# DLRM/CIN tower: dense-layer accumulators moved to other PSUM banks, and the per-block diagonal scatter of later blocks moved from the scalar to the vector engine

A Trainium2 kernel in raw Bass, reviewed for correctness before it was run.

## The reference

~~~python
import numpy as np
import jax
import jax.numpy as jnp
def _softmax(x, axis=-1):
    return jax.nn.softmax(x, axis=axis)
def _gelu(x):
    return jax.nn.gelu(x, approximate=True)
def _silu(x):
    return jax.nn.silu(x)
def _sigmoid(x):
    return jax.nn.sigmoid(x)
def _layernorm(x, axis=-1, eps=1e-05):
    m = jnp.mean(x, axis=axis, keepdims=True)
    v = jnp.var(x, axis=axis, keepdims=True)
    return (x - m) / jnp.sqrt(v + eps)
def _scatter_add(tgt, idx, src, axis=0):
    return tgt.at[idx].add(src)
def _segment_sum(src, seg, n):
    return jax.ops.segment_sum(src, seg, n)
kernel_name = 'mk_dlrm_tower_d1_rec_r8_32f0d0'
def setup_inputs(seed: int=0):
    np.random.seed(seed)
    _w = jnp.asarray
    def _rec_inputs():
        import jax
        import jax.numpy as jnp
        _tk = jax.random.key(seed)
        dense_ctx = jax.random.normal(jax.random.fold_in(_tk, 190), (512, 16), jnp.float32)
        ids = jnp.stack([jax.random.randint(jax.random.fold_in(_tk, 200 + f), (512,), 0, v, jnp.int32) for f, v in enumerate([1250, 1250, 1000, 1000, 1000, 12500, 12500, 1250, 12500, 1000, 1000, 125000, 125000, 1250, 12500, 12500, 12500, 1000, 125000, 125000, 125000, 12500, 12500, 1000, 125000, 12500])], axis=1)
        tbl_0 = 0.05 * jax.random.normal(jax.random.fold_in(_tk, 500 + 0), (1250, 32), jnp.float32)
        tbl_1 = 0.05 * jax.random.normal(jax.random.fold_in(_tk, 500 + 1), (1250, 32), jnp.float32)
        tbl_2 = 0.05 * jax.random.normal(jax.random.fold_in(_tk, 500 + 2), (1000, 32), jnp.float32)
        tbl_3 = 0.05 * jax.random.normal(jax.random.fold_in(_tk, 500 + 3), (1000, 32), jnp.float32)
        tbl_4 = 0.05 * jax.random.normal(jax.random.fold_in(_tk, 500 + 4), (1000, 32), jnp.float32)
        tbl_5 = 0.05 * jax.random.normal(jax.random.fold_in(_tk, 500 + 5), (12500, 32), jnp.float32)
        tbl_6 = 0.05 * jax.random.normal(jax.random.fold_in(_tk, 500 + 6), (12500, 32), jnp.float32)
        tbl_7 = 0.05 * jax.random.normal(jax.random.fold_in(_tk, 500 + 7), (1250, 32), jnp.float32)
        tbl_8 = 0.05 * jax.random.normal(jax.random.fold_in(_tk, 500 + 8), (12500, 32), jnp.float32)
        tbl_9 = 0.05 * jax.random.normal(jax.random.fold_in(_tk, 500 + 9), (1000, 32), jnp.float32)
        tbl_10 = 0.05 * jax.random.normal(jax.random.fold_in(_tk, 500 + 10), (1000, 32), jnp.float32)
        tbl_11 = 0.05 * jax.random.normal(jax.random.fold_in(_tk, 500 + 11), (125000, 32), jnp.float32)
        tbl_12 = 0.05 * jax.random.normal(jax.random.fold_in(_tk, 500 + 12), (125000, 32), jnp.float32)
        tbl_13 = 0.05 * jax.random.normal(jax.random.fold_in(_tk, 500 + 13), (1250, 32), jnp.float32)
        tbl_14 = 0.05 * jax.random.normal(jax.random.fold_in(_tk, 500 + 14), (12500, 32), jnp.float32)
        tbl_15 = 0.05 * jax.random.normal(jax.random.fold_in(_tk, 500 + 15), (12500, 32), jnp.float32)
        tbl_16 = 0.05 * jax.random.normal(jax.random.fold_in(_tk, 500 + 16), (12500, 32), jnp.float32)
        tbl_17 = 0.05 * jax.random.normal(jax.random.fold_in(_tk, 500 + 17), (1000, 32), jnp.float32)
        tbl_18 = 0.05 * jax.random.normal(jax.random.fold_in(_tk, 500 + 18), (125000, 32), jnp.float32)
        tbl_19 = 0.05 * jax.random.normal(jax.random.fold_in(_tk, 500 + 19), (125000, 32), jnp.float32)
        tbl_20 = 0.05 * jax.random.normal(jax.random.fold_in(_tk, 500 + 20), (125000, 32), jnp.float32)
        tbl_21 = 0.05 * jax.random.normal(jax.random.fold_in(_tk, 500 + 21), (12500, 32), jnp.float32)
        tbl_22 = 0.05 * jax.random.normal(jax.random.fold_in(_tk, 500 + 22), (12500, 32), jnp.float32)
        tbl_23 = 0.05 * jax.random.normal(jax.random.fold_in(_tk, 500 + 23), (1000, 32), jnp.float32)
        tbl_24 = 0.05 * jax.random.normal(jax.random.fold_in(_tk, 500 + 24), (125000, 32), jnp.float32)
        tbl_25 = 0.05 * jax.random.normal(jax.random.fold_in(_tk, 500 + 25), (12500, 32), jnp.float32)
        _rk = jax.random.fold_in(_tk, 7)
        W_top1 = 0.0606339 * jax.random.normal(jax.random.fold_in(_tk, 801), (272, 512), jnp.float32)
        W_top2 = 0.0441942 * jax.random.normal(jax.random.fold_in(_tk, 802), (512, 256), jnp.float32)
        W_top3 = 0.0625 * jax.random.normal(jax.random.fold_in(_tk, 803), (256, 1), jnp.float32)
        b_top1 = jnp.zeros((512,), jnp.float32)
        b_top2 = jnp.zeros((256,), jnp.float32)
        return (dense_ctx, ids, tbl_0, tbl_1, tbl_2, tbl_3, tbl_4, tbl_5, tbl_6, tbl_7, tbl_8, tbl_9, tbl_10, tbl_11, tbl_12, tbl_13, tbl_14, tbl_15, tbl_16, tbl_17, tbl_18, tbl_19, tbl_20, tbl_21, tbl_22, tbl_23, tbl_24, tbl_25, W_top1, b_top1, W_top2, b_top2, W_top3)
    dense_ctx, ids, tbl_0, tbl_1, tbl_2, tbl_3, tbl_4, tbl_5, tbl_6, tbl_7, tbl_8, tbl_9, tbl_10, tbl_11, tbl_12, tbl_13, tbl_14, tbl_15, tbl_16, tbl_17, tbl_18, tbl_19, tbl_20, tbl_21, tbl_22, tbl_23, tbl_24, tbl_25, W_top1, b_top1, W_top2, b_top2, W_top3 = _rec_inputs()
    def _L0_rec_setup():
        import jax, jax.numpy as jnp
        import numpy as np
        M_FIELDS = 26
        H1 = 128
        H2 = 128
        BATCH = 256
        EMB_K = 32
        def _cin_layer(x_prev, x0, W, b):
            return jnp.einsum('bik,bjk,hij->bhk', x_prev, x0, W) + b[None, :, None]
        key = jax.random.key(seed)
        k0, k1, k2, k3, k4 = jax.random.split(key, 5)
        inputs = jax.random.normal(k0, (BATCH, M_FIELDS, EMB_K), dtype=jnp.float32)
        W1 = jax.random.normal(k1, (H1, M_FIELDS, M_FIELDS), dtype=jnp.float32) * 0.05
        b1 = jax.random.normal(k2, (H1,), dtype=jnp.float32) * 0.05
        W2 = jax.random.normal(k3, (H2, H1, M_FIELDS), dtype=jnp.float32) * 0.05
        b2 = jax.random.normal(k4, (H2,), dtype=jnp.float32) * 0.05
        return {'inputs': inputs, 'W1': W1, 'b1': b1, 'W2': W2, 'b2': b2}
    _L0_rec_all = _L0_rec_setup()
    _L0_rec_in = {k: v for k, v in _L0_rec_all.items() if k in ('W1', 'b1', 'W2', 'b2')}
    del _L0_rec_all
    return {'dense_ctx': dense_ctx, 'ids': ids, 'tbl_0': tbl_0, 'tbl_1': tbl_1, 'tbl_2': tbl_2, 'tbl_3': tbl_3, 'tbl_4': tbl_4, 'tbl_5': tbl_5, 'tbl_6': tbl_6, 'tbl_7': tbl_7, 'tbl_8': tbl_8, 'tbl_9': tbl_9, 'tbl_10': tbl_10, 'tbl_11': tbl_11, 'tbl_12': tbl_12, 'tbl_13': tbl_13, 'tbl_14': tbl_14, 'tbl_15': tbl_15, 'tbl_16': tbl_16, 'tbl_17': tbl_17, 'tbl_18': tbl_18, 'tbl_19': tbl_19, 'tbl_20': tbl_20, 'tbl_21': tbl_21, 'tbl_22': tbl_22, 'tbl_23': tbl_23, 'tbl_24': tbl_24, 'tbl_25': tbl_25, 'W_top1': W_top1, 'b_top1': b_top1, 'W_top2': W_top2, 'b_top2': b_top2, 'W_top3': W_top3, 'L0_rec_W1': _L0_rec_in['W1'], 'L0_rec_b1': _L0_rec_in['b1'], 'L0_rec_W2': _L0_rec_in['W2'], 'L0_rec_b2': _L0_rec_in['b2']}
def reference(dense_ctx, ids, tbl_0, tbl_1, tbl_2, tbl_3, tbl_4, tbl_5, tbl_6, tbl_7, tbl_8, tbl_9, tbl_10, tbl_11, tbl_12, tbl_13, tbl_14, tbl_15, tbl_16, tbl_17, tbl_18, tbl_19, tbl_20, tbl_21, tbl_22, tbl_23, tbl_24, tbl_25, W_top1, b_top1, W_top2, b_top2, W_top3, L0_rec_W1, L0_rec_b1, L0_rec_W2, L0_rec_b2):
    import jax
    import jax.numpy as jnp
    def _L0_rec_ref(inputs, W1, b1, W2, b2):
        import jax, jax.numpy as jnp
        import numpy as np
        M_FIELDS = 26
        H1 = 128
        H2 = 128
        BATCH = 256
        EMB_K = 32
        def _cin_layer(x_prev, x0, W, b):
            return jnp.einsum('bik,bjk,hij->bhk', x_prev, x0, W) + b[None, :, None]
        x1 = _cin_layer(inputs, inputs, W1, b1)
        x2 = _cin_layer(x1, inputs, W2, b2)
        res = jnp.concatenate([x1, x2], axis=1)
        return jnp.sum(res, axis=-1)
    e = jnp.stack([tbl_0[ids[:, 0]], tbl_1[ids[:, 1]], tbl_2[ids[:, 2]], tbl_3[ids[:, 3]], tbl_4[ids[:, 4]], tbl_5[ids[:, 5]], tbl_6[ids[:, 6]], tbl_7[ids[:, 7]], tbl_8[ids[:, 8]], tbl_9[ids[:, 9]], tbl_10[ids[:, 10]], tbl_11[ids[:, 11]], tbl_12[ids[:, 12]], tbl_13[ids[:, 13]], tbl_14[ids[:, 14]], tbl_15[ids[:, 15]], tbl_16[ids[:, 16]], tbl_17[ids[:, 17]], tbl_18[ids[:, 18]], tbl_19[ids[:, 19]], tbl_20[ids[:, 20]], tbl_21[ids[:, 21]], tbl_22[ids[:, 22]], tbl_23[ids[:, 23]], tbl_24[ids[:, 24]], tbl_25[ids[:, 25]]], axis=1)
    z = _L0_rec_ref(e, L0_rec_W1, L0_rec_b1, L0_rec_W2, L0_rec_b2)
    z = z.reshape(z.shape[0], -1)
    h = jnp.concatenate([z, dense_ctx], axis=1)
    h = jnp.maximum(h @ W_top1 + b_top1, 0.0)
    h = jnp.maximum(h @ W_top2 + b_top2, 0.0)
    y = h @ W_top3
    return y
_drawn_inputs = setup_inputs
def setup_inputs(seed=0):
    import zlib
    import numpy as np
    out = dict(_drawn_inputs(seed))
    spreads = {'b_top1': (0.0, 0.8), 'b_top2': (0.0, 0.8)}
    factors = {'tbl_0': 8.0,
     'tbl_1': 8.0,
     'tbl_2': 8.0,
     'tbl_3': 8.0,
     'tbl_4': 8.0,
     'tbl_5': 8.0,
     'tbl_6': 8.0,
     'tbl_7': 8.0,
     'tbl_8': 8.0,
     'tbl_9': 8.0,
     'tbl_10': 8.0,
     'tbl_11': 8.0,
     'tbl_12': 8.0,
     'tbl_13': 8.0,
     'tbl_14': 8.0,
     'tbl_15': 8.0,
     'tbl_16': 8.0,
     'tbl_17': 8.0,
     'tbl_18': 8.0,
     'tbl_19': 8.0,
     'tbl_20': 8.0,
     'tbl_21': 7.526,
     'tbl_22': 8.0,
     'tbl_23': 8.0,
     'tbl_24': 8.0,
     'tbl_25': 8.0,
     'L0_rec_W1': 8.0,
     'L0_rec_W2': 3.983,
     'dense_ctx': 6.003}
    for name, (base, spread) in spreads.items():
        noise = np.random.default_rng([zlib.crc32(name.encode()), seed]).standard_normal(out[name].shape)
        drawn = base * np.exp(spread * noise) if base else spread * noise
        out[name] = jnp.asarray(drawn.astype(out[name].dtype))
    for name, factor in factors.items():
        out[name] = (out[name] * factor).astype(out[name].dtype)
    return out
~~~

## The kernel before

This version passed the check below.

~~~python
from contextlib import ExitStack
import concourse.bass as bass
from concourse import mybir
F32 = mybir.dt.float32
I32 = mybir.dt.int32
ALU = mybir.AluOpType
ACT = mybir.ActivationFunctionType
P = 128
QUARTERS = 4
ROWS = P // QUARTERS
def tri(j):
    return j * (j + 1) // 2
def dlrm_tower(nc, dense, ids, tables, W_top1, b_top1, W_top2, b_top2, W_top3, W1, b1, W2, b2, out):
    BATCH, ND = dense.shape
    NF = ids.shape[1]
    K = tables[0].shape[1]
    H = W1.shape[0]
    H1, H2 = W_top2.shape
    BLOCKS = BATCH // P
    assert H == P and K == P // QUARTERS and BATCH % P == 0 and H1 % P == 0 and H2 % P == 0
    M1, M2 = H1 // P, H2 // P
    HALF = NF // 2
    assert NF == 2 * HALF and tri(HALF) + 1 <= 96
    NP = tri(HALF)
    ALONE = 96
    ROWS_OF = [ALONE, ALONE + HALF]
    NCH = 2
    NL = NF + 1
    WIDE = NL * QUARTERS
    PER = 4
    GROUPS = ROWS // PER
    NG = NCH * GROUPS
    RING = 4
    assert PER * WIDE <= 512 and NG % RING == 0
    SHORT, SPLIT, MOVED, HOST = 7, 7, 8, 9
    assert tri(SHORT) <= 32 < tri(SPLIT + 1) <= 64 and tri(MOVED + 1) <= 64 and tri(HOST + 1) <= 64
    MOVES = 5
    N_OWN = HALF - HOST
    PER_CHUNK = N_OWN + HALF
    N_CROSS = (HALF - 1) // QUARTERS
    assert N_CROSS * QUARTERS == HALF - 1
    N_Z1 = NCH + N_CROSS
    N_SLOTS = N_Z1 + NCH * PER_CHUNK
    def own(c, l):
        return N_Z1 + c * PER_CHUNK + l - HOST
    def cross(c, m):
        return N_Z1 + c * PER_CHUNK + N_OWN + m
    STAY = [[(own(c, l), HALF * c + l, tri(l + 1)) for l in range(HOST + 1, HALF)] +
            [(cross(c, m), HALF * (1 - c) + m, NP + 1) for m in range(SPLIT + 2, HALF)] for c in range(NCH)]
    MOVE = [[(cross(c, m), HALF * (1 - c) + m, ALONE + tri(SHORT)) for m in range(SHORT)] +
            [(cross(c, SPLIT), HALF * (1 - c) + SPLIT, P),
             (cross(c, SPLIT + 1), HALF * (1 - c) + SPLIT + 1, ALONE + tri(SPLIT + 1) - 32),
             (own(c, HOST), HALF * c + HOST, 64 + tri(MOVED + 1))] for c in range(NCH)]
    FIRST, SECOND = 3, 9
    EARLY = 3
    JOIN_A = [(0, 0, 3), (0, 3, 6), (0, 6, 9), (0, 9, HALF), (1, 1, 5), (1, 5, 9), (1, 9, HALF)]
    LATE = 2
    PACK_AT = [8, 11]
    SPREAD_AT = [12, 13, 14, 15, 22, 23, 24, 25]
    PARTS = [0, HALF, NF]
    CUTS = [0, HALF, NF - 3, NF]
    NCUT = len(CUTS) - 1
    SAME = HALF * (HALF + 1)
    FW = SAME + HALF * HALF + 1
    with ExitStack() as ctx:
        def sb(name, shape, dt=F32):
            return ctx.enter_context(nc.sbuf_tensor(name, shape, dt))
        def bank(name):
            return ctx.enter_context(nc.psum_tensor(name, [P, 512], F32))
        def sem(name):
            return ctx.enter_context(nc.semaphore(name))
        idx = sb("idx", [P, BLOCKS + 1, NF], I32)
        idx_now = sb("idx_now", [P, NF], I32)
        emb = sb("emb", [P, NF, K])
        embT = sb("embT", [P, ROWS, NF])
        diag = sb("diag", [P, ROWS, NF + 1, QUARTERS])
        pairs = [sb(f"pairs{c}", [P, ROWS, ROWS_OF[c]]) for c in range(NCH)]
        room_t = sb("room_t", [P, NCH, NL, P])
        T = [room_t[:, c, :, :] for c in range(NCH)]
        w2t = room_t[:, :, :, :].rearrange("p c l h -> p (c l) h")[:, 0:NF, :]
        across = sb("across", [P, N_CROSS, P])
        w1_nat = sb("w1_nat", [P, NF, NF])
        w1f = sb("w1f", [P, FW])
        F = sb("F", [P, NF, FW])
        same = F[:, :, 0:SAME].rearrange("p c (r s) -> p c r s", s=HALF + 1)
        mixed = F[:, :, SAME:FW - 1].rearrange("p c (b a) -> p c b a", a=HALF)
        room_w = sb("room_w", [P, max(N_SLOTS * P, H * NF)])
        w2_nat = room_w[:, 0:H * NF].rearrange("p (i l) -> p i l", l=NF)
        w12 = room_w[:, 0:N_SLOTS * P].rearrange("p (s h) -> p s h", h=P)
        w12t = sb("w12t", [P, N_SLOTS, P])
        zero = sb("zero", [P, 1])
        one = sb("one", [P, 1])
        top1 = sb("top1", [P, 2, H1])
        top1d = sb("top1d", [ND + 1, H1])
        top2 = sb("top2", [P, M1, H2])
        top3 = sb("top3", [P, M2])
        b2_sb = sb("b2_sb", [P, 1])
        kb2 = sb("kb2", [P, 1])
        bt2 = sb("bt2", [P, M2])
        dense_nat = sb("dense_nat", [P, BLOCKS, ND + 1])
        denseT = sb("denseT", [ND + 1, BLOCKS, P])
        ident = sb("ident", [P, P])
        z = sb("z", [P, 2, P])
        h1 = sb("h1", [P, M1, P])
        h2 = sb("h2", [P, M2, P])
        y = sb("y", [1, P])
        ring = [bank(f"ring{n}") for n in range(RING)]
        z2_ps = bank("z2_ps")
        z1_ps = bank("z1_ps")
        h2_ps = [bank("h2_ps0"), bank("h2_ps1")]
        turn_ps = [h2_ps[0], h2_ps[1], z1_ps]
        assert M1 == RING and M2 == 2
        h1_at = [ring[m][:, 0:P] for m in range(M1)]
        h2_at = [h2_ps[m][:, 0:P] for m in range(M2)]
        y_ps = h2_ps[0][0:1, P:2 * P]
        s_ids = sem("s_ids")
        s_w1 = sem("s_w1")
        s_w2 = sem("s_w2")
        s_dense = sem("s_dense")
        s_top = sem("s_top")
        s_ident0 = sem("s_ident0")
        s_ident = sem("s_ident")
        s_idx = sem("s_idx")
        s_emb = [sem(f"s_emb{f}") for f in range(NF)]
        s_room = sem("s_room")
        s_set = sem("s_set")
        s_clear = sem("s_clear")
        s_w1f0 = sem("s_w1f0")
        s_w1f = sem("s_w1f")
        s_turned = sem("s_turned")
        s_pairs = sem("s_pairs")
        s_fold = sem("s_fold")
        s_packed = sem("s_packed")
        s_w12t = sem("s_w12t")
        s_kb2 = sem("s_kb2")
        s_diag = sem("s_diag")
        s_dT_ps = sem("s_dT_ps")
        s_dT = sem("s_dT")
        s_w2t_ps = sem("s_w2t_ps")
        s_w2t = sem("s_w2t")
        s_F_ps = sem("s_F_ps")
        s_F = sem("s_F")
        s_w12_ps = sem("s_w12_ps")
        s_w12 = sem("s_w12")
        s_T_ps = sem("s_T_ps")
        s_T = sem("s_T")
        s_z2_ps = sem("s_z2_ps")
        s_z1_ps = sem("s_z1_ps")
        s_z2 = sem("s_z2")
        s_z1 = sem("s_z1")
        s_h1_ps = sem("s_h1_ps")
        s_h1 = sem("s_h1")
        s_h2_ps = sem("s_h2_ps")
        s_h2 = sem("s_h2")
        s_y_ps = sem("s_y_ps")
        s_y = sem("s_y")
        s_out = sem("s_out")
        GROUP_ENDS = [0, N_Z1 + N_OWN, N_Z1 + PER_CHUNK, N_SLOTS]
        W12_BATCHES = [[range(n, min(n + 4, end)) for n in range(first, end, 4)]
                       for first, end in zip(GROUP_ENDS, GROUP_ENDS[1:])]
        BATCH_0 = [0, len(W12_BATCHES[0]), len(W12_BATCHES[0]) + len(W12_BATCHES[1])]
        N_BATCHES = BATCH_0[-1] + len(W12_BATCHES[-1])
        assert BATCH_0[1] <= len(turn_ps)
        AT = GROUPS + GROUPS // 2
        W2_BATCHES = [range(n, min(n + 4, NF)) for n in range(0, NF, 4)]
        NTOP = 7
        block = ctx.enter_context(nc.Block())
        @block.sync
        def _(sp):
            sp.dma_start(idx[:, 0:BLOCKS, :], ids.rearrange("(q p) f -> p q f", p=P)).then_inc(s_ids, 16)
            sp.dma_start(room_w[0:P // 2, 0:H * NF], W2.rearrange("h i l -> h (i l)")[0:P // 2, :]).then_inc(s_w2, 16)
            sp.dma_start(w1_nat[:, :, :], W1).then_inc(s_w1, 16)
            sp.dma_start(w1f[:, FW - 1:FW], b1.rearrange("(p o) -> p o", o=1)).then_inc(s_w1, 16)
            sp.dma_start(dense_nat[:, :, 0:ND], dense.rearrange("(q p) d -> p q d", p=P)).then_inc(s_dense, 16)
            sp.wait_ge(s_F_ps, 1)
            sp.dma_start(top1[:, :, :], W_top1[0:2 * P, :].rearrange("(c p) n -> p c n", p=P)).then_inc(s_top, 16)
            sp.dma_start(top1d[0:ND, :], W_top1[2 * P:2 * P + ND, :]).then_inc(s_top, 16)
            sp.dma_start(top1d[ND:ND + 1, :], b_top1.rearrange("(o n) -> o n", o=1)).then_inc(s_top, 16)
            sp.dma_start(top2[:, :, :], W_top2.rearrange("(c p) n -> p c n", p=P)).then_inc(s_top, 16)
            sp.dma_start(b2_sb[:, :], b2.rearrange("(p o) -> p o", o=1)).then_inc(s_top, 16)
            with nc.allow_non_contiguous_dma(reason="a few hundred words"):
                sp.dma_start(bt2[:, :], b_top2.rearrange("(c p) -> p c", p=P)).then_inc(s_top, 16)
                sp.dma_start(top3[:, :], W_top3.rearrange("(c p) o -> p (c o)", p=P)).then_inc(s_top, 16)
            with nc.sync.Fori(0, BLOCKS) as b:
                sp.wait_ge(s_y, b + 1)
                sp.dma_start(out[bass.ds(b * P, P), :].rearrange("p o -> o p"), y[:, :]).then_inc(s_out, 16)
            sp.wait_ge(s_out, 16 * BLOCKS)
        @block.gpsimd
        def _(pool):
            nc.gpsimd.memset(ident[:, :], 0.0).then_inc(s_ident0, 1)
            pool.wait_ge(s_ident0, 1)
            nc.gpsimd.affine_select(out=ident[:, :], in_=ident[:, :], compare_op=ALU.not_equal, fill=1.0, base=0,
                                    pattern=[[-1, P]], channel_multiplier=1).then_inc(s_ident, 1)
            def gathers(b, later):
                for part in range(len(PARTS) - 1):
                    pool.wait_ge(s_idx, b * (len(PARTS) - 1) + part + 1)
                    if later:
                        pool.sem_inc(s_room, 1)
                    for f in range(PARTS[part], PARTS[part + 1]):
                        nc.gpsimd.indirect_dma_start(emb[:, f, :], None, tables[f],
                                                     bass.IndirectOffsetOnAxis(ap=idx_now[:, f:f + 1], axis=0)
                                                     ).then_inc(s_emb[f], 16)
            gathers(0, False)
            with nc.gpsimd.Fori(1, BLOCKS) as b:
                gathers(b, True)
        @block.scalar
        def _(act):
            act.dma_start(room_w[P // 2:P, 0:H * NF], W2.rearrange("h i l -> h (i l)")[P // 2:P, :]).then_inc(s_w2, 16)
            act.wait_ge(s_set, 1)
            nc.scalar.copy(diag[:, :, :, :].rearrange("p r l q -> p (r l q)"),
                           zero[:, 0:1].to_broadcast([P, ROWS * NL * QUARTERS])).then_inc(s_clear, 1)
            nc.scalar.copy(w12t[:, :, :].rearrange("p s n -> p (s n)"),
                           zero[:, 0:1].to_broadcast([P, N_SLOTS * P])).then_inc(s_clear, 1)
            act.wait_ge(s_clear, 1)
            for q in range(QUARTERS):
                last = nc.scalar.copy(diag[q * ROWS:(q + 1) * ROWS, :, NF, q],
                                      one[q * ROWS:(q + 1) * ROWS, 0:1].to_broadcast([ROWS, ROWS]))
            last.then_inc(s_clear, 1)
            act.wait_ge(s_dT_ps, 1)
            nc.scalar.copy(denseT[:, :, :].rearrange("p b (r q) -> p b q r", q=QUARTERS),
                           h2_ps[0][0:ND + 1, :].rearrange("p (b q r) -> p b q r", b=BLOCKS, q=QUARTERS)).then_inc(s_dT, 1)
            def keep_w2t(n):
                batch = W2_BATCHES[n]
                act.wait_ge(s_w2t_ps, n + 1)
                nc.scalar.copy(w2t[:, batch[0]:batch[-1] + 1, :], turn_ps[n % 2 + 1][:, 0:len(batch) * P].rearrange(
                    "p (l h) -> p l h", h=P)).then_inc(s_w2t, 1)
            def spread(b, part, q):
                f0, f1 = CUTS[part], CUTS[part + 1]
                quarter = slice(q * ROWS, (q + 1) * ROWS)
                if q == 0:
                    act.wait_ge(s_turned, NF * b + f1)
                last = nc.scalar.copy(diag[quarter, :, f0:f1, q], embT[quarter, :, f0:f1])
                if q == QUARTERS - 1:
                    last.then_inc(s_diag, 1)
            keep_w2t(0)
            keep_w2t(1)
            for c in range(NF):
                act.wait_ge(s_F_ps, c + 1)
                nc.scalar.copy(F[:, c, :], ring[c % RING][:, 0:FW]).then_inc(s_F, 1)
                if c % 4 == 3 and c // 4 + 2 < len(W2_BATCHES):
                    keep_w2t(c // 4 + 2)
                if c in SPREAD_AT:
                    part, q = divmod(SPREAD_AT.index(c), QUARTERS)
                    spread(0, part, q)
            for part in range(len(SPREAD_AT) // QUARTERS, NCUT):
                for q in range(QUARTERS):
                    spread(0, part, q)
            def keep_T(b, first, end):
                for n in range(first, end):
                    c, g = divmod(n, GROUPS)
                    act.wait_ge(s_T_ps, NG * b + n + 1)
                    rows = ROWS_OF[c]
                    src = ring[n % RING][0:rows, 0:PER * WIDE].rearrange("p (r l q) -> p l r q", r=PER, q=QUARTERS)
                    dst = T[c][0:rows, :, g * PER * QUARTERS:(g + 1) * PER * QUARTERS].rearrange(
                        "p l (r q) -> p l r q", q=QUARTERS)
                    nc.scalar.copy(dst, src).then_inc(s_T, 1)
            def keep_z(b):
                act.wait_ge(s_z2_ps, b + 1)
                nc.scalar.activation(z[:, 1, :], z2_ps[:, 0:P], ACT.Identity, bias=kb2[:, 0:1]).then_inc(s_z2, 1)
                act.wait_ge(s_z1_ps, b + 1)
                nc.scalar.copy(z[:, 0, :], z1_ps[:, 0:P]).then_inc(s_z1, 1)
            def relu1(b):
                for m in range(M1):
                    act.wait_ge(s_h1_ps, M1 * b + m + 1)
                    nc.scalar.activation(h1[:, m, :], h1_at[m], ACT.Relu).then_inc(s_h1, 1)
            def relu2(b):
                for m in range(M2):
                    act.wait_ge(s_h2_ps, M2 * b + m + 1)
                    nc.scalar.activation(h2[:, m, :], h2_at[m], ACT.Relu,
                                         bias=bt2[:, m:m + 1]).then_inc(s_h2, 1)
            def keep_y(b, later=True):
                act.wait_ge(s_y_ps, b + 1)
                if later:
                    act.wait_ge(s_out, 16 * b)
                nc.scalar.copy(y[:, :].rearrange("p (q r) -> p r q", q=QUARTERS),
                               y_ps.rearrange("p (r q) -> p r q", q=QUARTERS)).then_inc(s_y, 1)
            def keep_w12(group):
                for n, slots in enumerate(W12_BATCHES[group], BATCH_0[group]):
                    act.wait_ge(s_w12_ps, n + 1)
                    nc.scalar.copy(w12[:, slots[0]:slots[-1] + 1, :], turn_ps[n % len(turn_ps)][:, 0:len(slots) * P].rearrange(
                        "p (s h) -> p s h", h=P)).then_inc(s_w12, 1)
            def spread_part(b, part):
                for q in range(QUARTERS):
                    spread(b, part, q)
            def layers(b, later=True, next_block=True):
                keep_z(b)
                relu1(b)
                relu2(b)
                if next_block:
                    for part in range(1, NCUT - 1):
                        spread_part(b + 1, part)
                keep_y(b, later)
                if next_block:
                    spread_part(b + 1, NCUT - 1)
            keep_w12(0)
            keep_T(0, 0, AT)
            keep_w12(1)
            keep_T(0, AT, NG)
            act.wait_ge(s_top, 16 * NTOP)
            nc.scalar.mul(kb2[:, :], b2_sb[:, :], float(K)).then_inc(s_kb2, 1)
            keep_w12(2)
            act.wait_ge(s_kb2, 1)
            spread_part(1, 0)
            layers(0, False)
            with nc.scalar.Fori(1, BLOCKS - 1) as b:
                keep_T(b, 0, NG)
                spread_part(b + 1, 0)
                layers(b)
            keep_T(BLOCKS - 1, 0, NG)
            layers(BLOCKS - 1, next_block=False)
        @block.vector
        def _(dve):
            nc.vector.memset(zero[:, :], 0.0)
            nc.vector.memset(one[:, :], 1.0).then_inc(s_set, 1)
            nc.vector.memset(dense_nat[:, :, ND:ND + 1], 1.0)
            nc.vector.memset(idx[:, BLOCKS, :], 0)
            nc.vector.memset(across[:, :, :], 0.0)
            for c in range(NCH):
                nc.vector.memset(pairs[c][:, :, NP:NP + 1], 1.0)
                last = nc.vector.memset(pairs[c][:, :, NP + 1:ALONE], 0.0)
            last.then_inc(s_set, 1)
            dve.wait_ge(s_ids, 16)
            for part in range(len(PARTS) - 1):
                fields = slice(PARTS[part], PARTS[part + 1])
                nc.vector.tensor_copy(idx_now[:, fields], idx[:, 0, fields]).then_inc(s_idx, 1)
            def turn(b, f):
                dve.wait_ge(s_emb[f], 16 * (b + 1))
                nc.vector.transpose(embT[:, :, f], emb[:, f, :]).then_inc(s_turned, 1)
                if f + 1 in PARTS:
                    fields = slice(PARTS[PARTS.index(f + 1) - 1], f + 1)
                    ids_next = idx[:, bass.ds(b + 1, 1), fields].rearrange("p o f -> p (o f)")
                    nc.vector.tensor_copy(idx_now[:, fields], ids_next).then_inc(s_idx, 1)
            def multiply(b, f):
                c, j = divmod(f, HALF)
                f0 = HALF * c
                dve.wait_ge(s_turned, NF * b + f + 1)
                last = nc.vector.tensor_tensor(pairs[c][:, :, tri(j):tri(j + 1)], embT[:, :, f0:f + 1],
                                               embT[:, :, f:f + 1].to_broadcast([P, ROWS, j + 1]), ALU.mult)
                if j == HALF - 1:
                    last.then_inc(s_pairs, 1)
            def add_alone():
                nc.vector.tensor_copy(pairs[1][:, :, ALONE:ALONE + HALF], embT[:, :, 0:HALF])
            def products(b, c, later, first=0, end=HALF):
                if later and c == 0:
                    dve.wait_ge(s_pairs, NCH * b)
                for j in range(first, end + (end == HALF)):
                    f = HALF * c + j
                    if j < HALF:
                        if later and f in CUTS:
                            dve.wait_ge(s_diag, NCUT * (b - 1) + 1 + CUTS.index(f))
                        turn(b, f)
                    if j == 0:
                        if later:
                            dve.wait_ge(s_T_ps, NG * b - NG + GROUPS * (c + 1))
                        if c == 1:
                            add_alone()
                    else:
                        multiply(b, f - 1)
                    if later == "pack" and c == 0 and j in PACK_AT:
                        pack(b - 1, PACK_AT.index(j))
            def pack(b, c):
                own_l, cross_l = HALF * c, HALF * (1 - c)
                dve.wait_ge(s_T, NG * b + GROUPS * (c + 1))
                if c == 1:
                    alone = T[1][ALONE:ALONE + HALF, HALF:NF, :]
                    for q in range(QUARTERS):
                        nc.vector.tensor_copy(across[q * ROWS:q * ROWS + HALF, :, :],
                                              alone[:, q * N_CROSS:(q + 1) * N_CROSS, :])
                    nc.vector.tensor_copy(T[0][ALONE:ALONE + HALF, NF, :], alone[:, HALF - 1, :]).then_inc(s_packed, 1)
                nc.vector.tensor_copy(T[c][ALONE:ALONE + tri(SHORT), cross_l:cross_l + SHORT, :],
                                      T[c][0:tri(SHORT), own_l:own_l + SHORT, :])
                nc.vector.tensor_copy(T[c][ALONE:P, cross_l + SPLIT, :], T[c][0:32, own_l + SPLIT, :])
                left = tri(SPLIT + 1) - 32
                nc.vector.tensor_copy(T[c][ALONE:ALONE + left, cross_l + SPLIT + 1, :],
                                      T[c][32:32 + left, own_l + SPLIT, :]).then_inc(s_packed, 1)
                if c == 1:
                    dve.wait_ge(s_packed, MOVES * b + 3)
                nc.vector.tensor_copy(T[c][64:64 + tri(MOVED + 1), own_l + HOST, :],
                                      T[c][0:tri(MOVED + 1), own_l + MOVED, :]).then_inc(s_packed, 1)
            def own_rows(c, l0, l1, j, n):
                at = tri(j)
                if l1 <= SHORT:
                    return [(w12t[:, cross(c, l0):cross(c, l1), ALONE + at:ALONE + at + n], 0, n)]
                if l0 == SPLIT:
                    low = max(0, min(n, 32 - at))
                    return [(w12t[:, cross(c, l0 + k):cross(c, l0 + k) + 1, ALONE + at + i0 - 32 * k:ALONE + at + i1 - 32 * k],
                             i0, i1) for k, i0, i1 in ((0, 0, low), (1, low, n)) if i0 < i1]
                if l0 == MOVED:
                    return [(w12t[:, own(c, HOST):own(c, HOST) + 1, 64 + at:64 + at + n], 0, n)]
                return [(w12t[:, own(c, l0):own(c, l1), at:at + n], 0, n)]
            def ranges(l0):
                ends = ((0, SHORT), (SPLIT, MOVED), (MOVED, HOST), (HOST, HALF))
                return [(max(a, l0), b) for a, b in ends if max(a, l0) < b]
            def F_own(c, w, a, b):
                w = slice(HALF * c + w.start, HALF * c + w.stop) if isinstance(w, slice) else HALF * c + w
                if c == 0:
                    return same[:, w, a, b]
                return same[:, w, b, slice(a.start + 1, a.stop + 1) if isinstance(a, slice) else a + 1]
            def join_own(c, step, first=0, end=HALF):
                swap = "p i l -> p l i"
                for j in range(first, end):
                    if step == 0:
                        for l0, l1 in [r for r in ranges(j) if r[0] == j]:
                            for rows, i0, i1 in own_rows(c, j, j + 1, j, j + 1):
                                last = nc.vector.tensor_copy(rows[:, 0, :], F_own(c, j, j, slice(i0, i1)))
                        for l0, l1 in ranges(j + 1):
                            for rows, i0, i1 in own_rows(c, l0, l1, j, j + 1):
                                second = F_own(c, j, slice(l0, l1), slice(i0, i1))
                                last = nc.vector.tensor_tensor(rows, F_own(c, slice(l0, l1), j, slice(i0, i1)),
                                                               second if c == 0 else second.rearrange(swap), ALU.add)
                    elif j > 0:
                        for l0, l1 in ranges(j):
                            for rows, i0, i1 in own_rows(c, l0, l1, j, j):
                                third = F_own(c, slice(i0, i1), slice(l0, l1), j)
                                last = nc.vector.tensor_tensor(rows, rows, third.rearrange(swap), ALU.add)
                return last
            def join_cross(c, step):
                swap = "p i l -> p l i"
                for j in range(HALF):
                    rows = w12t[:, cross(c, 0):cross(c, HALF), tri(j):tri(j) + j + 1]
                    if step == 0 and c == 0:
                        last = nc.vector.tensor_tensor(rows, same[:, HALF:NF, j, 0:j + 1], mixed[:, j, :, 0:j + 1], ALU.add)
                    elif step == 0:
                        last = nc.vector.tensor_tensor(rows, same[:, 0:HALF, 0:j + 1, j + 1],
                                                       mixed[:, HALF + j, 0:j + 1, :].rearrange(swap), ALU.add)
                    elif j > 0:
                        third = mixed[:, 0:j, :, j] if c == 0 else mixed[:, HALF:HALF + j, j, :]
                        rows = rows[:, :, 0:j]
                        last = nc.vector.tensor_tensor(rows, rows, third.rearrange(swap), ALU.add)
                if step == 0:
                    other = slice(HALF * (1 - c), HALF * (2 - c))
                    last = nc.vector.tensor_copy(w12t[:, cross(c, 0):cross(c, HALF), NP:NP + 1], F[:, other, FW - 1:FW])
                return last
            products(0, 0, False, 0, FIRST)
            dve.wait_ge(s_w1, 32)
            w1_same = w1f[:, 0:SAME].rearrange("p (r s) -> p r s", s=HALF + 1)
            w1_mixed = w1f[:, SAME:FW - 1].rearrange("p (b a) -> p b a", a=HALF)
            turned = w1_nat[:, :, :].rearrange("p a b -> p b a")
            flat = w1_nat[:, :, :].rearrange("p a b -> p (a b)")
            nc.vector.tensor_tensor(w1_mixed, w1_nat[:, HALF:NF, 0:HALF], turned[:, HALF:NF, 0:HALF], ALU.add)
            nc.vector.tensor_tensor(w1_same[:, :, 0:HALF], w1_nat[:, 0:HALF, 0:HALF], turned[:, 0:HALF, 0:HALF],
                                    ALU.add).then_inc(s_w1f0, 1)
            dve.wait_ge(s_w1f0, 1)
            for r in range(HALF):
                b_r = HALF + r
                last = nc.vector.tensor_tensor(w1_same[:, r, r + 1:HALF + 1], w1_nat[:, b_r, b_r:NF],
                                               turned[:, b_r, b_r:NF], ALU.add)
            last.then_inc(s_w1f0, 1)
            dve.wait_ge(s_w1f0, 2)
            nc.vector.tensor_copy(w1f[:, 0:SAME:HALF + 2], flat[:, 0:HALF * (NF + 1) - NF:NF + 1])
            nc.vector.tensor_copy(w1f[:, 1:SAME:HALF + 2], flat[:, HALF * (NF + 1):NF * NF:NF + 1]).then_inc(s_w1f, 1)
            products(0, 0, False, FIRST, SECOND)
            dve.wait_ge(s_w1f, 1)
            dve.wait_ge(s_clear, 2)
            for j in range(HALF):
                nc.vector.tensor_copy(w12t[:, 0, tri(j):tri(j + 1)], w1_same[:, j, 0:j + 1])
                nc.vector.tensor_copy(w12t[:, 1, tri(j):tri(j + 1)], w1_same[:, 0:j + 1, j + 1])
            nc.vector.tensor_copy(w12t[:, 0, NP:NP + 1], w1f[:, FW - 1:FW])
            nc.vector.tensor_copy(w12t[:, 0, ALONE:ALONE + HALF], w1_mixed[:, HALF - 1, :])
            for q in range(QUARTERS):
                nc.vector.tensor_copy(w12t[:, NCH:N_Z1, q * ROWS:q * ROWS + HALF],
                                      w1_mixed[:, q * N_CROSS:(q + 1) * N_CROSS, :])
            products(0, 0, False, SECOND)
            products(0, 1, False, 0, EARLY)
            dve.wait_ge(s_F, HALF)
            f = HALF + EARLY
            for step, first, end in JOIN_A:
                turn(0, f)
                f += 1
                if step == 1 and first == 1:
                    dve.wait_ge(s_fold, 1)
                last = join_own(0, step, first, end)
                if step == 0 and end == HALF:
                    last.then_inc(s_fold, 1)
            last.then_inc(s_w12t, 1)
            waiting = list(range(HALF + EARLY - 1, NF))
            for f in range(f, NF):
                turn(0, f)
                for f1 in waiting[:LATE]:
                    multiply(0, f1)
                waiting = waiting[LATE:]
            for f1 in waiting:
                multiply(0, f1)
            dve.wait_ge(s_F, NF)
            join_cross(0, 0).then_inc(s_fold, 1)
            dve.wait_ge(s_fold, 2)
            join_cross(0, 1).then_inc(s_w12t, 1)
            pack(0, 0)
            join_cross(1, 0)
            join_own(1, 0).then_inc(s_fold, 1)
            dve.wait_ge(s_fold, 3)
            join_cross(1, 1)
            join_own(1, 1).then_inc(s_w12t, 1)
            pack(0, 1)
            products(1, 0, True)
            products(1, 1, True)
            with nc.vector.Fori(2, BLOCKS) as b:
                products(b, 0, "pack")
                products(b, 1, True)
            pack(BLOCKS - 1, 0)
            pack(BLOCKS - 1, 1)
        @block.tensor
        def _(pe):
            pe.wait_ge(s_ident, 1)
            pe.wait_ge(s_dense, 16)
            pe.wait_ge(s_set, 2)
            for b in range(BLOCKS):
                last = nc.tensor.transpose(h2_ps[0][0:ND + 1, b * P:(b + 1) * P], dense_nat[:, b, :], ident[:, :])
            last.then_inc(s_dT_ps, 1)
            pe.wait_ge(s_w2, 32)
            def turn_w2(n):
                batch = W2_BATCHES[n]
                if n >= 2:
                    pe.wait_ge(s_w2t, n - 1)
                for l in batch:
                    last = nc.tensor.transpose(turn_ps[n % 2 + 1][:, (l - batch[0]) * P:(l - batch[0] + 1) * P],
                                               w2_nat[:, :, l], ident[:, :])
                last.then_inc(s_w2t_ps, 1)
            turn_w2(0)
            turn_w2(1)
            pe.wait_ge(s_w1f, 1)
            for c in range(NF):
                pe.wait_ge(s_w2t, c // 4 + 1)
                if c >= RING:
                    pe.wait_ge(s_F, c - RING + 1)
                nc.tensor.matmul(ring[c % RING][:, 0:FW], w2t[:, c, :], w1f[:, :],
                                 start=True, stop=True).then_inc(s_F_ps, 1)
                if c % 4 == 1 and c // 4 + 2 < len(W2_BATCHES):
                    turn_w2(c // 4 + 2)
            def sums(b, first, end, fresh=False):
                for n in range(first, end):
                    c, g = divmod(n, GROUPS)
                    if n == first:
                        pe.wait_ge(s_pairs, NCH * b + c + 1)
                    if n == 0:
                        pe.wait_ge(s_diag, NCUT * (b + 1))
                    if not fresh or n >= RING:
                        pe.wait_ge(s_T, NG * b + n - RING + 1)
                    for i in range(PER):
                        r = g * PER + i
                        last = nc.tensor.matmul(ring[n % RING][0:ROWS_OF[c], i * WIDE:(i + 1) * WIDE], pairs[c][:, r, :],
                                                diag[:, r, :, :], start=True, stop=True)
                    last.then_inc(s_T_ps, 1)
            def turn_w12(group):
                pe.wait_ge(s_w12t, group + 1)
                for n, slots in enumerate(W12_BATCHES[group], BATCH_0[group]):
                    if n >= len(turn_ps):
                        pe.wait_ge(s_w12, n + 1 - len(turn_ps))
                    for i, slot in enumerate(slots):
                        last = nc.tensor.transpose(turn_ps[n % len(turn_ps)][:, i * P:(i + 1) * P], w12t[:, slot, :], ident[:, :])
                    last.then_inc(s_w12_ps, 1)
            def add_z2(c, slots, first=False, last=False):
                for i, (slot, l, k) in enumerate(slots):
                    done = nc.tensor.matmul(z2_ps[:, 0:P], w12[0:k, slot, :], T[c][0:k, l, :],
                                            start=(first and i == 0), stop=(last and i == len(slots) - 1))
                return done
            def weigh_chunk0(b):
                pe.wait_ge(s_T, NG * b + NG)
                add_z2(0, STAY[0], first=True)
                pe.wait_ge(s_packed, MOVES * b + 2)
                add_z2(0, MOVE[0])
            def weigh_chunk1(b):
                add_z2(1, STAY[1])
                pe.wait_ge(s_packed, MOVES * b + 3)
                o = z1_ps[:, 0:P]
                k = ALONE + HALF
                nc.tensor.matmul(o, w12[0:k, 0, :], T[0][0:k, NF, :], start=True, stop=False)
                nc.tensor.matmul(o, w12[0:NP, 1, :], T[1][0:NP, NF, :], start=False, stop=False)
                for i in range(N_CROSS):
                    last = nc.tensor.matmul(o, w12[0:k, NCH + i, :], across[0:k, i, :], start=False,
                                            stop=(i == N_CROSS - 1))
                last.then_inc(s_z1_ps, 1)
                pe.wait_ge(s_packed, MOVES * (b + 1))
                add_z2(1, MOVE[1], last=True).then_inc(s_z2_ps, 1)
            def layer1(b, dense_block):
                for m in range(M1):
                    cols = slice(m * P, (m + 1) * P)
                    nc.tensor.matmul(h1_at[m], top1d[:, cols], dense_block, start=True, stop=False)
                    if m == 0:
                        pe.wait_ge(s_z1, b + 1)
                    nc.tensor.matmul(h1_at[m], top1[:, 0, cols], z[:, 0, :], start=False, stop=False)
                for m in range(M1):
                    if m == 0:
                        pe.wait_ge(s_z2, b + 1)
                    nc.tensor.matmul(h1_at[m], top1[:, 1, m * P:(m + 1) * P], z[:, 1, :], start=False,
                                     stop=True).then_inc(s_h1_ps, 1)
            def layer2(b):
                for m in range(M2):
                    for c in range(M1):
                        if m == 0:
                            pe.wait_ge(s_h1, M1 * b + c + 1)
                        last = nc.tensor.matmul(h2_at[m], top2[:, c, m * P:(m + 1) * P], h1[:, c, :],
                                                start=(c == 0), stop=(c == M1 - 1))
                    last.then_inc(s_h2_ps, 1)
            def layer3(b):
                for m in range(M2):
                    pe.wait_ge(s_h2, M2 * b + m + 1)
                    last = nc.tensor.matmul(y_ps, top3[:, m:m + 1], h2[:, m, :], start=(m == 0), stop=(m == M2 - 1))
                last.then_inc(s_y_ps, 1)
            pe.wait_ge(s_dT, 1)
            pe.wait_ge(s_w2t, len(W2_BATCHES))
            turn_w12(0)
            pe.wait_ge(s_F, NF)
            pe.wait_ge(s_clear, 3)
            sums(0, 0, GROUPS, True)
            sums(0, GROUPS, AT)
            turn_w12(1)
            sums(0, AT, NG)
            pe.wait_ge(s_w12, BATCH_0[2])
            weigh_chunk0(0)
            turn_w12(2)
            pe.wait_ge(s_w12, N_BATCHES)
            weigh_chunk1(0)
            pe.wait_ge(s_top, 16 * NTOP)
            layer1(0, denseT[:, 0, :])
            layer2(0)
            layer3(0)
            with nc.tensor.Fori(1, BLOCKS) as b:
                sums(b, 0, GROUPS)
                sums(b, GROUPS, NG)
                weigh_chunk0(b)
                weigh_chunk1(b)
                layer1(b, denseT[:, bass.ds(b, 1), :].rearrange("p o n -> p (o n)"))
                layer2(b)
                layer3(b)
def kernel(**inputs):
    import numpy as np
    import concourse.bacc as bacc
    from concourse.bass_utils import run_bass_kernel_spmd as run
    nc = bacc.Bacc("TRN2", target_bir_lowering=False, num_devices=1)
    arrays, aps = {}, {}
    for name, value in inputs.items():
        a = np.ascontiguousarray(value)
        arrays[f"in_{name}"] = a
        aps[name] = nc.dram_tensor(f"in_{name}", a.shape, mybir.dt.from_np(a.dtype), kind="ExternalInput").ap()
    batch, fields = aps["ids"].shape
    out = nc.dram_tensor("out_y", (batch, 1), F32, kind="ExternalOutput").ap()
    dlrm_tower(nc, aps["dense_ctx"], aps["ids"], [aps[f"tbl_{f}"] for f in range(fields)],
               aps["W_top1"], aps["b_top1"], aps["W_top2"], aps["b_top2"], aps["W_top3"],
               aps["L0_rec_W1"], aps["L0_rec_b1"], aps["L0_rec_W2"], aps["L0_rec_b2"], out)
    return run(nc, [arrays], core_ids=[0]).results[0]["out_y"]
~~~

## The change

The version shortens the tail of each batch block. The first dense layer leaves the ring banks for two banks of its own with two output tiles each, so its dense-feature matmuls can run before the interaction sums are weighed and one Relu can clear a whole bank. The second and third layers reuse the banks that held `z2` and `z1`. Filling `diag` for blocks after the first moves from the scalar engine to the vector engine, in four pieces interleaved with the transposes and products, so the scalar engine only evacuates PSUM.

~~~diff
--- before.py
+++ after.py
@@ -54,8 +54,9 @@
     FIRST, SECOND = 3, 9
     EARLY = 3
     JOIN_A = [(0, 0, 3), (0, 3, 6), (0, 6, 9), (0, 9, HALF), (1, 1, 5), (1, 5, 9), (1, 9, HALF)]
     LATE = 2
+    SPREAD_TO = [HALF, 19, 23, NF]
     PACK_AT = [8, 11]
     SPREAD_AT = [12, 13, 14, 15, 22, 23, 24, 25]
     PARTS = [0, HALF, NF]
     CUTS = [0, HALF, NF - 3, NF]
@@ -106,14 +107,14 @@
         y = sb("y", [1, P])
         ring = [bank(f"ring{n}") for n in range(RING)]
         z2_ps = bank("z2_ps")
         z1_ps = bank("z1_ps")
-        h2_ps = [bank("h2_ps0"), bank("h2_ps1")]
-        turn_ps = [h2_ps[0], h2_ps[1], z1_ps]
-        assert M1 == RING and M2 == 2
-        h1_at = [ring[m][:, 0:P] for m in range(M1)]
-        h2_at = [h2_ps[m][:, 0:P] for m in range(M2)]
-        y_ps = h2_ps[0][0:1, P:2 * P]
+        h1_ps = [bank("h1_ps0"), bank("h1_ps1")]
+        turn_ps = [h1_ps[0], h1_ps[1], z1_ps]
+        assert M1 % 2 == 0 and M1 // 2 * P <= 512 and M2 == 2
+        M1H = M1 // 2
+        h2_at = [z2_ps[:, 0:P], z1_ps[:, 0:P]]
+        y_ps = z2_ps[0:1, P:2 * P]
         s_ids = sem("s_ids")
         s_w1 = sem("s_w1")
         s_w2 = sem("s_w2")
         s_dense = sem("s_dense")
@@ -132,8 +133,9 @@
         s_fold = sem("s_fold")
         s_packed = sem("s_packed")
         s_w12t = sem("s_w12t")
         s_kb2 = sem("s_kb2")
+        s_diag0 = sem("s_diag0")
         s_diag = sem("s_diag")
         s_dT_ps = sem("s_dT_ps")
         s_dT = sem("s_dT")
         s_w2t_ps = sem("s_w2t_ps")
@@ -217,22 +219,22 @@
                                       one[q * ROWS:(q + 1) * ROWS, 0:1].to_broadcast([ROWS, ROWS]))
             last.then_inc(s_clear, 1)
             act.wait_ge(s_dT_ps, 1)
             nc.scalar.copy(denseT[:, :, :].rearrange("p b (r q) -> p b q r", q=QUARTERS),
-                           h2_ps[0][0:ND + 1, :].rearrange("p (b q r) -> p b q r", b=BLOCKS, q=QUARTERS)).then_inc(s_dT, 1)
+                           h1_ps[0][0:ND + 1, :].rearrange("p (b q r) -> p b q r", b=BLOCKS, q=QUARTERS)).then_inc(s_dT, 1)
             def keep_w2t(n):
                 batch = W2_BATCHES[n]
                 act.wait_ge(s_w2t_ps, n + 1)
                 nc.scalar.copy(w2t[:, batch[0]:batch[-1] + 1, :], turn_ps[n % 2 + 1][:, 0:len(batch) * P].rearrange(
                     "p (l h) -> p l h", h=P)).then_inc(s_w2t, 1)
-            def spread(b, part, q):
+            def spread(part, q):
                 f0, f1 = CUTS[part], CUTS[part + 1]
                 quarter = slice(q * ROWS, (q + 1) * ROWS)
                 if q == 0:
-                    act.wait_ge(s_turned, NF * b + f1)
+                    act.wait_ge(s_turned, f1)
                 last = nc.scalar.copy(diag[quarter, :, f0:f1, q], embT[quarter, :, f0:f1])
                 if q == QUARTERS - 1:
-                    last.then_inc(s_diag, 1)
+                    last.then_inc(s_diag0, 1)
             keep_w2t(0)
             keep_w2t(1)
             for c in range(NF):
                 act.wait_ge(s_F_ps, c + 1)
@@ -240,12 +242,12 @@
                 if c % 4 == 3 and c // 4 + 2 < len(W2_BATCHES):
                     keep_w2t(c // 4 + 2)
                 if c in SPREAD_AT:
                     part, q = divmod(SPREAD_AT.index(c), QUARTERS)
-                    spread(0, part, q)
+                    spread(part, q)
             for part in range(len(SPREAD_AT) // QUARTERS, NCUT):
                 for q in range(QUARTERS):
-                    spread(0, part, q)
+                    spread(part, q)
             def keep_T(b, first, end):
                 for n in range(first, end):
                     c, g = divmod(n, GROUPS)
                     act.wait_ge(s_T_ps, NG * b + n + 1)
@@ -259,11 +261,12 @@
                 nc.scalar.activation(z[:, 1, :], z2_ps[:, 0:P], ACT.Identity, bias=kb2[:, 0:1]).then_inc(s_z2, 1)
                 act.wait_ge(s_z1_ps, b + 1)
                 nc.scalar.copy(z[:, 0, :], z1_ps[:, 0:P]).then_inc(s_z1, 1)
             def relu1(b):
-                for m in range(M1):
-                    act.wait_ge(s_h1_ps, M1 * b + m + 1)
-                    nc.scalar.activation(h1[:, m, :], h1_at[m], ACT.Relu).then_inc(s_h1, 1)
+                for half in range(2):
+                    act.wait_ge(s_h1_ps, 2 * b + half + 1)
+                    nc.scalar.activation(h1[:, half * M1H:(half + 1) * M1H, :], h1_ps[half][:, 0:M1H * P].rearrange(
+                        "p (m n) -> p m n", n=P), ACT.Relu).then_inc(s_h1, 1)
             def relu2(b):
                 for m in range(M2):
                     act.wait_ge(s_h2_ps, M2 * b + m + 1)
                     nc.scalar.activation(h2[:, m, :], h2_at[m], ACT.Relu,
@@ -278,37 +281,25 @@
                 for n, slots in enumerate(W12_BATCHES[group], BATCH_0[group]):
                     act.wait_ge(s_w12_ps, n + 1)
                     nc.scalar.copy(w12[:, slots[0]:slots[-1] + 1, :], turn_ps[n % len(turn_ps)][:, 0:len(slots) * P].rearrange(
                         "p (s h) -> p s h", h=P)).then_inc(s_w12, 1)
-            def spread_part(b, part):
-                for q in range(QUARTERS):
-                    spread(b, part, q)
-            def layers(b, later=True, next_block=True):
+            def layers(b, later=True):
                 keep_z(b)
                 relu1(b)
                 relu2(b)
-                if next_block:
-                    for part in range(1, NCUT - 1):
-                        spread_part(b + 1, part)
                 keep_y(b, later)
-                if next_block:
-                    spread_part(b + 1, NCUT - 1)
             keep_w12(0)
             keep_T(0, 0, AT)
             keep_w12(1)
             keep_T(0, AT, NG)
             act.wait_ge(s_top, 16 * NTOP)
             nc.scalar.mul(kb2[:, :], b2_sb[:, :], float(K)).then_inc(s_kb2, 1)
             keep_w12(2)
             act.wait_ge(s_kb2, 1)
-            spread_part(1, 0)
             layers(0, False)
-            with nc.scalar.Fori(1, BLOCKS - 1) as b:
+            with nc.scalar.Fori(1, BLOCKS) as b:
                 keep_T(b, 0, NG)
-                spread_part(b + 1, 0)
                 layers(b)
-            keep_T(BLOCKS - 1, 0, NG)
-            layers(BLOCKS - 1, next_block=False)
         @block.vector
         def _(dve):
             nc.vector.memset(zero[:, :], 0.0)
             nc.vector.memset(one[:, :], 1.0).then_inc(s_set, 1)
@@ -339,16 +330,21 @@
                 if j == HALF - 1:
                     last.then_inc(s_pairs, 1)
             def add_alone():
                 nc.vector.tensor_copy(pairs[1][:, :, ALONE:ALONE + HALF], embT[:, :, 0:HALF])
+            def spread(b, f0, f1):
+                for q in range(QUARTERS):
+                    quarter = slice(q * ROWS, (q + 1) * ROWS)
+                    last = nc.vector.tensor_copy(diag[quarter, :, f0:f1, q], embT[quarter, :, f0:f1])
+                if f1 == NF:
+                    last.then_inc(s_diag, 1)
             def products(b, c, later, first=0, end=HALF):
                 if later and c == 0:
                     dve.wait_ge(s_pairs, NCH * b)
+                    dve.wait_ge(s_diag, b - 1) if later == "pack" else dve.wait_ge(s_diag0, NCUT)
                 for j in range(first, end + (end == HALF)):
                     f = HALF * c + j
                     if j < HALF:
-                        if later and f in CUTS:
-                            dve.wait_ge(s_diag, NCUT * (b - 1) + 1 + CUTS.index(f))
                         turn(b, f)
                     if j == 0:
                         if later:
                             dve.wait_ge(s_T_ps, NG * b - NG + GROUPS * (c + 1))
@@ -357,8 +353,14 @@
                     else:
                         multiply(b, f - 1)
                     if later == "pack" and c == 0 and j in PACK_AT:
                         pack(b - 1, PACK_AT.index(j))
+                    if later and f + 1 in SPREAD_TO and j < HALF:
+                        n = SPREAD_TO.index(f + 1)
+                        if n == 0:
+                            dve.wait_ge(s_T_ps, NG * b)
+                        dve.wait_ge(s_turned, NF * b + f + 1)
+                        spread(b, SPREAD_TO[n - 1] if n else 0, f + 1)
             def pack(b, c):
                 own_l, cross_l = HALF * c, HALF * (1 - c)
                 dve.wait_ge(s_T, NG * b + GROUPS * (c + 1))
                 if c == 1:
@@ -504,9 +506,9 @@
             pe.wait_ge(s_ident, 1)
             pe.wait_ge(s_dense, 16)
             pe.wait_ge(s_set, 2)
             for b in range(BLOCKS):
-                last = nc.tensor.transpose(h2_ps[0][0:ND + 1, b * P:(b + 1) * P], dense_nat[:, b, :], ident[:, :])
+                last = nc.tensor.transpose(h1_ps[0][0:ND + 1, b * P:(b + 1) * P], dense_nat[:, b, :], ident[:, :])
             last.then_inc(s_dT_ps, 1)
             pe.wait_ge(s_w2, 32)
             def turn_w2(n):
                 batch = W2_BATCHES[n]
@@ -531,10 +533,12 @@
                 for n in range(first, end):
                     c, g = divmod(n, GROUPS)
                     if n == first:
                         pe.wait_ge(s_pairs, NCH * b + c + 1)
-                    if n == 0:
-                        pe.wait_ge(s_diag, NCUT * (b + 1))
+                    if n == 0 and fresh:
+                        pe.wait_ge(s_diag0, NCUT)
+                    elif n == 0:
+                        pe.wait_ge(s_diag, b)
                     if not fresh or n >= RING:
                         pe.wait_ge(s_T, NG * b + n - RING + 1)
                     for i in range(PER):
                         r = g * PER + i
@@ -571,28 +575,30 @@
                                             stop=(i == N_CROSS - 1))
                 last.then_inc(s_z1_ps, 1)
                 pe.wait_ge(s_packed, MOVES * (b + 1))
                 add_z2(1, MOVE[1], last=True).then_inc(s_z2_ps, 1)
-            def layer1(b, dense_block):
+            def h1_at(m):
+                return h1_ps[m // M1H][:, m % M1H * P:(m % M1H + 1) * P]
+            def layer1_dense(dense_block):
                 for m in range(M1):
-                    cols = slice(m * P, (m + 1) * P)
-                    nc.tensor.matmul(h1_at[m], top1d[:, cols], dense_block, start=True, stop=False)
-                    if m == 0:
-                        pe.wait_ge(s_z1, b + 1)
-                    nc.tensor.matmul(h1_at[m], top1[:, 0, cols], z[:, 0, :], start=False, stop=False)
-                for m in range(M1):
-                    if m == 0:
-                        pe.wait_ge(s_z2, b + 1)
-                    nc.tensor.matmul(h1_at[m], top1[:, 1, m * P:(m + 1) * P], z[:, 1, :], start=False,
-                                     stop=True).then_inc(s_h1_ps, 1)
+                    nc.tensor.matmul(h1_at(m), top1d[:, m * P:(m + 1) * P], dense_block, start=(m % M1H == 0), stop=False)
+            def layer1(b):
+                for part, ready in ((0, s_z1), (1, s_z2)):
+                    pe.wait_ge(ready, b + 1)
+                    for m in range(M1):
+                        last = nc.tensor.matmul(h1_at(m), top1[:, part, m * P:(m + 1) * P], z[:, part, :], start=False,
+                                                stop=(part == 1 and m % M1H == M1H - 1))
+                        if part == 1 and m % M1H == M1H - 1:
+                            last.then_inc(s_h1_ps, 1)
             def layer2(b):
-                for m in range(M2):
-                    for c in range(M1):
-                        if m == 0:
-                            pe.wait_ge(s_h1, M1 * b + c + 1)
-                        last = nc.tensor.matmul(h2_at[m], top2[:, c, m * P:(m + 1) * P], h1[:, c, :],
-                                                start=(c == 0), stop=(c == M1 - 1))
-                    last.then_inc(s_h2_ps, 1)
+                for half in range(2):
+                    pe.wait_ge(s_h1, 2 * b + half + 1)
+                    for m in range(M2):
+                        for c in range(half * M1H, (half + 1) * M1H):
+                            last = nc.tensor.matmul(h2_at[m], top2[:, c, m * P:(m + 1) * P], h1[:, c, :],
+                                                    start=(c == 0), stop=(c == M1 - 1))
+                        if half == 1:
+                            last.then_inc(s_h2_ps, 1)
             def layer3(b):
                 for m in range(M2):
                     pe.wait_ge(s_h2, M2 * b + m + 1)
                     last = nc.tensor.matmul(y_ps, top3[:, m:m + 1], h2[:, m, :], start=(m == 0), stop=(m == M2 - 1))
@@ -609,19 +615,21 @@
             pe.wait_ge(s_w12, BATCH_0[2])
             weigh_chunk0(0)
             turn_w12(2)
             pe.wait_ge(s_w12, N_BATCHES)
+            pe.wait_ge(s_top, 16 * NTOP)
+            layer1_dense(denseT[:, 0, :])
             weigh_chunk1(0)
-            pe.wait_ge(s_top, 16 * NTOP)
-            layer1(0, denseT[:, 0, :])
+            layer1(0)
             layer2(0)
             layer3(0)
             with nc.tensor.Fori(1, BLOCKS) as b:
                 sums(b, 0, GROUPS)
                 sums(b, GROUPS, NG)
+                layer1_dense(denseT[:, bass.ds(b, 1), :].rearrange("p o n -> p (o n)"))
                 weigh_chunk0(b)
                 weigh_chunk1(b)
-                layer1(b, denseT[:, bass.ds(b, 1), :].rearrange("p o n -> p (o n)"))
+                layer1(b)
                 layer2(b)
                 layer3(b)
 def kernel(**inputs):
     import numpy as np
~~~

## The check

The check is the build for the chip, then a run in the instruction-level simulator with its race detector on. The run must end, and the outputs must be finite and agree with the reference within bounds. The ways it can end:

A. it passes
B. a data race: two accesses to the same memory (SBUF, PSUM or DRAM) that nothing orders, a PSUM bank conflict among them
C. a semaphore race: a wait that different increments can meet, or an increment or clear that is not ordered with a wait and can change what the wait sees
D. deadlock or hang: instructions wait on each other for ever, whether the build finds the cycle, the simulator stops, or the run times out
E. NaN or inf turns up in an output or on the way
F. wrong values: finite, but they differ from the reference by more than the check allows
G. a read of memory that was never written or still holds another tile's data, or an access out of bounds
H. the build refuses the kernel: no space, an operand or instruction that the hardware rules do not allow, or a check of the builder such as low-precision accumulation
I. the chip stops the program with an error

## The review, before the run

Sizes: BLOCKS=4, NF=26, HALF=13, NG=16, GROUPS=8, M1=4, M1H=2, M2=2, NCUT=3. PSUM holds four ring banks, `z2_ps`, `z1_ps` and two `h1_ps` banks, which is eight.

**`diag`, PE reads against DVE writes.**
- The first piece of block b waits `dve.wait_ge(s_T_ps, NG * b)`, so all 16 groups of block b-1 are done. Later pieces follow in DVE order.
- PE waits `s_diag >= b`. One increment per block comes from the piece with `f1 == NF`, giving 1, 2, 3 for blocks 1 to 3.
- Block 0 uses `s_diag0 >= NCUT`. Two ACT parts come from `SPREAD_AT` and one from the loop after it, which makes 3.
- `SPREAD_TO = [13, 19, 23, 26]` fires at c=0 j=12, then c=1 j=5, 9 and 12. The pieces cover 0:13, 13:19, 19:23 and 23:26, so no field is missed. The extra trip j=13 is excluded by `j < HALF`.

**`diag`, writer against writer.** Block 1 on DVE follows ACT's block 0 through `s_diag0`. Blocks 2 and 3 wait `s_diag >= b - 1`.

**`embT`.**
- `spread` reads it after `s_turned >= NF*b+f+1`, issued after `turn(b, f)`.
- `turn(b+1, 0)` overwrites it only after `s_pairs >= NCH*(b+1)` and the `s_diag` wait, so the last multiply and last spread have finished.
- ACT's block 0 reads finish before `turn(1, 0)` through `s_diag0`.

**Deadlock.** In blocks 2 and 3, `pack(b-1, 1)` at j=11 already waits for `s_T` to reach 16·b, so the j=12 wait on `s_T_ps` adds nothing. Block 1 comes after `pack(0, 1)`, which is equivalent. Sums of block b-1 need only DVE work issued in block b-1. ACT no longer waits on DVE for later blocks, which removes a dependency edge.

**`h1_ps`.**
- The banks first hold the dense and weight transposes. PE waits `s_dT`, all of `s_w2t` and `s_w12 >= N_BATCHES` before `layer1_dense(0)`.
- For b≥1, `relu1(b-1)` is finished because `layer2(b-1)` waited `s_h1 >= 2(b-1)+2`.
- `s_h1_ps` and `s_h1` each rise by two per block and every wait uses `2 * b + half + 1`.

**Accumulation flags in `h1_ps`.** This place deserves the least trust. Tiles m=0 and m=1 share a bank, and only m=0 has `start`. As the Trainium skill's page "PSUM — Partial Sum Buffer" describes, a starting matmul clears the written-bits of the whole 2 KiB bank on the quadrants it writes, here all four. The first m=1 matmul therefore overwrites the old transposes in columns 128:256, and the later ones add. No other start enters that bank until the final `stop` on m=1 or m=3. Setting `start` on both tiles would open two groups in one bank; this code avoids it.

**`z2_ps` and `z1_ps` as h2.** `layer2` first writes after `s_h1 >= 2b+1`, and `relu1` follows both copies of `keep_z` on ACT. The interleaved halves are safe because m=0 and m=1 lie in different banks.

**`y_ps` in `z2_ps`.** `layer3` m=0 starts after `s_h2 >= 2b+1`, so the h2 group is closed and read; clearing its bits costs nothing. `weigh_chunk0(b+1)` waits `s_T >= NG*(b+1)+NG`. ACT produces that count after `keep_y(b)`, so y is read before z2 is restarted. The old kernel relied on ACT order in the same way.

**Bank conflicts.** While ACT reads `h1_ps[0]`, PE writes `h1_ps[1]`; while ACT reads `h1_ps[1]`, PE writes, after `s_h1`, the z banks. While ACT reads h2 tile 0 in `z2_ps`, PE finishes tile 1 in `z1_ps`. While ACT reads `z1_ps`, PE writes y in `z2_ps`. During `layer1_dense(b)` ACT is on the ring.

**Ring.** It no longer holds h1, and in later blocks `s_T >= NG*b + n - RING + 1` orders its reuse. For b=1, n=0 that is 13, the copy of n=12 from the same bank.

**Shapes, inputs, numerics.** `relu1` has [128, 2, 128] on both sides. Each `spread` copy has one input, with input and output in the same 32-partition quadrant. `top1d` is read after `s_top >= 112`, seven DMAs of 16. The summation order of each layer is unchanged. No name from the removed `h2_ps` or `spread_part` remains.

Chances: A 90%, B 3%, C 1%, D 1%, E 1%, F 2%, G 1%, H 1%, I 0%.

Forecast: A

## The result

The version passed the check.

## Why

The shown result is that the version passed. No run with a part left out is shown, so the reasons below are read from the code, and each slip is marked "not run".

**Two output tiles in one `h1_ps` bank.** The line is `start=(m % M1H == 0)`, so only m=0 and m=2 start.
- The Trainium skill's page "PSUM — Partial Sum Buffer" says that a starting matmul clears the written-bits, not the data, of its whole bank on the quadrants it writes. Here all four quadrants are written.
- The first m=1 matmul therefore overwrites what its columns held (old transposes in block 0, the sums of the block before later on), and the z parts add.
- With `start=True` on every tile, m=1 would clear the bits of m=0. On a chip, the z part of m=0 would then overwrite its dense sum, which carries `b_top1`, giving finite wrong values (not run).

**`diag` refilled by DVE.**
- The first piece of block b waits `dve.wait_ge(s_T_ps, NG * b)`, so every group of block b-1 has been multiplied before its diagonal is overwritten. The other pieces follow on the same engine.
- In blocks 2 and 3, the `pack(b-1, 1)` at j=11 already waits for `s_T` to reach the same count, and j=12 comes after it.
- PE waits `pe.wait_ge(s_diag, b)`, and one increment per block, from the piece with `f1 == NF`, makes 1, 2 and 3.
- Had PE kept the old count `NCUT * (b + 1)` on `s_diag` for the blocks after the first, it would have waited for 6 on a semaphore that block 1 raises only to 1, and hung (not run).

**`embT` read just after it is written.** `spread` copies the field that `turn(b, f)` has just transposed on the same engine. The line `dve.wait_ge(s_turned, NF * b + f + 1)` orders the two. Without it, the copy is a same-engine read after write with no semaphore (not run).

**`embT` overwritten by the next block.**
- In blocks 2 and 3 the waits on `s_pairs` and on `s_diag` at `b - 1` come before the first transpose.
- Block 1 waits `dve.wait_ge(s_diag0, NCUT)` for the copies on ACT. `pack(0, 0)` before it waits for `s_T` to reach 8, which ACT counts only after those copies, so this wait repeats an order already there.

**`z2_ps` and `z1_ps` used again.**
- `layer2` writes them after `s_h1 >= 2b+1`. ACT raises that count after both copies of `keep_z`.
- `y_ps` lies in `z2_ps`. `layer3` m=0 waits for `s_h2` at 2b+1, so the tile in that bank has been read, while ACT may still read the other tile in `z1_ps`. With `y_ps` in `z1_ps`, that write could meet ACT's read in one bank (not run).
- `weigh_chunk0(b+1)` waits for all of `s_T` of its block, which ACT counts after `keep_y(b)`.
- `weigh_chunk1(b+1)` restarts `z1_ps` after `layer3(b)` waited for `s_h2` at 2b+2, so h2 tile 1 has been read.

**`h1_ps` written early.** In block 0, `layer1_dense` follows `pe.wait_ge(s_w12, N_BATCHES)`, so the weight transposes in those banks have been copied out. In later blocks, `layer2` of the block before waited for both Relu halves.

The evidence does not settle which of these waits are needed, nor whether the version is faster, since no timing is shown.

## On a chip

No run on a chip is shown. The shared `h1_ps` banks rest on the whole-bank clearing that the Trainium skill's page "PSUM — Partial Sum Buffer" reports as measured on trn2, and the same page says that a mistake there gives wrong numbers with no error. The code orders accesses to a shared bank by semaphores, but a pass in the simulator does not show how these engines overlap on silicon.

## The review in hindsight

The forecast was right. The deciding step was the one on accumulation flags: it named the place of least trust, applied the whole-bank clearing to `start=(m % M1H == 0)`, and saw that m=1 overwrites once and then adds. The counts for `diag`, with one increment per block against `pe.wait_ge(s_diag, b)`, closed the hang.

Two flaws are real but harmless. "During `layer1_dense(b)` ACT is on the ring" does not hold for block 0: `weigh_chunk0(0)` has waited for all 16 ring copies and PE has waited for every `s_w12` copy, so no ring copy is left for ACT, and it reads no bank at that point. In later blocks the ring banks and the `h1_ps` banks differ.

The review also followed the return of `z2_ps` to the next block but not that of `z1_ps`. That one is closed by `pe.wait_ge(s_h2, M2 * b + m + 1)` at m=1 in `layer3`, which PE passes before it restarts `z1_ps`.

## What to carry to other kernels

When two output tiles accumulate at the same time in one PSUM bank, on the same quadrants and in separate columns, check that no start follows the first matmul there until both sums are complete, because a start clears the written-bits of the whole bank on the quadrants it writes. When a buffer's filling moves to another engine, recount every wait on its semaphore and look again for orders that the old engine's program order gave for free. Where an engine reads what it has just written itself, look for a semaphore wait between the two.
